# Bidirectional Mamba, gated MLP, cosine attention and feed-forward with adaptive conditioning

A Trainium2 kernel in raw Bass, and a series of changes to it. Each change is traced through the code, then its result is given.

The kernel runs four batches, each with 128 scan rows (64 states in two directions), then a gated MLP, normalised-key attention and a feed-forward layer. The Vector engine scans state tiles into two row slots of `states`. Pool weights them by rows of C that the sync queue spreads from DRAM, and PE sums them in PSUM. ACT produces decays, activations and exponentials, while the projections of the next direction or batch are prepared between scan rows. Every engine has its own hand-written queue, and counting semaphores with initial credits such as `WEIGH_CREDIT` and `TILE_CREDIT` order all shared buffers and banks.

## The inputs

The reference program's inputs, by name, type and shape:

~~~text
x: float32 [4, 512, 256]
cond_1024: float32 [4, 256]
L0_cond_adaln_mamba_w: float32 [256, 768]
L0_cond_adaln_mamba_b: float32 [768]
L0_cond_adaln_mlp_w: float32 [256, 768]
L0_cond_adaln_mlp_b: float32 [768]
L0_cond_mlp_w1: float32 [256, 512]
L0_cond_mlp_w2: float32 [256, 512]
L0_cond_mlp_w3: float32 [512, 256]
L0_cond_fwd_in_w: float32 [256, 1024]
L0_cond_fwd_xproj_w: float32 [512, 640]
L0_cond_fwd_dt_bias: float32 [512]
L0_cond_fwd_A_log: float32 [512, 64]
L0_cond_fwd_D: float32 [512]
L0_cond_fwd_out_w: float32 [512, 256]
L0_cond_bwd_in_w: float32 [256, 1024]
L0_cond_bwd_xproj_w: float32 [512, 640]
L0_cond_bwd_dt_bias: float32 [512]
L0_cond_bwd_A_log: float32 [512, 64]
L0_cond_bwd_D: float32 [512]
L0_cond_bwd_out_w: float32 [512, 256]
L1_cond_mat_qkv_w: float32 [768, 256]
L1_cond_q_bias: float32 [256]
L1_cond_v_bias: float32 [256]
L1_cond_scale_mul: float32 [1, 16, 1, 1]
L1_cond_proj_w: float32 [256, 256]
L1_cond_proj_b: float32 [256]
L1_cond_ada_w: float32 [1536, 256]
L1_cond_ada_b: float32 [1536]
L1_cond_fc1_w: float32 [1024, 256]
L1_cond_fc1_b: float32 [1024]
L1_cond_fc2_w: float32 [256, 1024]
L1_cond_fc2_b: float32 [256]
~~~

## The kernel

This version passes the check below. Parts that the changes do not touch are left out, as marked.

~~~python
from contextlib import ExitStack
import concourse.bass as bass
from concourse import mybir
F32 = mybir.dt.float32
BF16 = mybir.dt.bfloat16
ALU = mybir.AluOpType
ACT = mybir.ActivationFunctionType
AX = mybir.AxisListType
P = 128
B = 4
L = 512
D = 256
DI = 512
NS = 64
HID = 512
FF = 1024
H = 16
HD = D // H
TT = L // P
KD = D // P
KI = DI // P
KH = HID // P
KF = FF // P
LANE = 32
HG = P // LANE
NG = H // HG
STEPS = TT * NG
UNITS = TT * H
LEAD = 31
LEAD_BANKS = 6
S_BANKS = 3
T_BANKS = HG
S_STEP = 3
PERIODS = UNITS // HG
S_PERIODS = (UNITS - LEAD) // S_STEP
Q_MAX_PERIOD = {HG * g - 2: g for g in range(1, NG)}
LANES_PERIOD = {HG * (g + 1) + 1: g for g in range(NG - 1)}
TURN_PERIODS = sorted(list(Q_MAX_PERIOD) + list(LANES_PERIOD)) + [PERIODS]
PAIR = 2
PAIRS = KI // PAIR
ROWS = 4
TURNS = NS // ROWS
HALF = ROWS // 2
SLOTS = 2
BATCH_ROWS = 2 * NS
TILE_CREDIT = SLOTS * KI
WEIGH_CREDIT = HALF * PAIRS + 1
LN_BANK = 6
O_BANK = 4
Y_TURN_AT = (61, 62)
WARM = 5
QK_BANK = 4
TURN_BANK = 6
LATE_TURN_AT = {1: 1, 4: 2, 7: 3}
INFLOW_BANKS = 2
GUEST_BANK = 2
SUM_LAG = KI + 2
DT_CAP = 30.0
IN_AT = (0, 1, 2, 4, 5, 6, 8, 9, 10, 12, 13, 14, 16, 17, 18, 20)
TANH_AT = (3, 6, 8, 11, 14, 16, 19, 22)
C_AT = (21, 22, 24, 25)
C_COPY_AT = 26
DT_AT = ((27, 28, 29, 30), (34, 35, 36, 37), (38, 40, 41, 42), (43, 44, 45, 46))
DT_CAP_AT = (31, 38, 43, 47)
DT_EXP_AT = (33, 40, 45, 49)
DT_LOG_AT = (34, 41, 46, 50)
DT_READY_AT = (34, 41, 46, 50)
DTX_AT = (35, 42, 47, 51)
B_TOK_AT = (48, 49, 50, 51)
B_COPY_AT = 53
DTX_TURN_AT = (52, 55, 56, 58)
DTX_COPY_AT = (54, 57, 58, 60)
AHEAD_STATS_AT = (8, 9, 10, 11)
AHEAD_AGGR_AT = 12
AHEAD_VAR_AT = 13
AHEAD_POWER_AT = 14
AHEAD_NORM_AT = (16, 17, 18, 19)
AHEAD_TURN_AT = (23, 31)
AHEAD_SHIFT_AT = (25, 33)
EPS_MAMBA = 1e-5
EPS_LN = 1e-6
EPS_NORM = 1e-12
MAX_SCALE_MUL = 4.605170185988092
SHIFT, SCALE = 0, 1
GATE_MAMBA, GATE_MLP, GAMMA1, GAMMA2 = range(4)
Q_BIAS, V_BIAS, PROJ_B, FC2_B = range(4)
INPUTS = {
# ... lines 88 to 109 left out
def build(nc, inp, out):
    ctx = ExitStack()
    with ctx:
        def sb(name, shape, dtype=F32):
            return ctx.enter_context(nc.sbuf_tensor(name, shape, dtype))
        def sem(name):
            return ctx.enter_context(nc.semaphore(name))
# ... lines 117 to 167 left out
        c_spill = nc.dram_tensor("c_spill", [2 * B, TURNS, 2, HALF * L], F32).ap()
        gate_spill = nc.dram_tensor("gate_spill", [B, 4 * D], F32).ap()
# ... lines 170 to 201 left out
        banks = [ctx.enter_context(nc.psum_tensor(f"bank{i}", [P, 512], F32))[:] for i in range(8)]
# ... lines 203 to 220 left out
        pads_ready = sem("pads_ready")
        diag_ready = sem("diag_ready")
        cond_ready = sem("cond_ready")
        a_exp_done = sem("a_exp_done")
# ... lines 225 to 236 left out
        ln_rstd = sem("ln_rstd")
        ln_norm = sem("ln_norm")
        ln_turned = sem("ln_turned")
        ln_ready = sem("ln_ready")
# ... lines 241 to 270 left out
        scanned = sem("scanned")
        weighed = sem("weighed")
        summed = sem("summed")
        y_ready = sem("y_ready")
# ... lines 275 to 299 left out
        qk_inv_ready = sem("qk_inv_ready")
        qk_unit = sem("qk_unit")
        qk_turned = sem("qk_turned")
        qk_t_ready = sem("qk_t_ready")
# ... lines 304 to 320 left out
        FIRST = ["cond", "mod_w", "mod_b", "gate_w", "gate_b"]
        SSM = ["dt_b", "a_log", "d_skip", "out_w"]
        REST = ["w3", "qkv_w", "row_b", "scale_mul", "proj_w", "fc1_b"]
        home = dict(cond=cond[:], mod_w=mod_w, mod_b=mod_b[:], gate_w=gate_w, gate_b=gate_b, dt_b=dt_b[:], a_log=a_log[:],
                    d_skip=d_skip[:], out_w=out_w[:], w3=w3[:], qkv_w=qkv_w[:], row_b=row_b[:], scale_mul=scale_mul[:],
                    proj_w=proj_w[:], fc1_b=fc1_b[:])
        ROW_INPUTS = ("gate_b", "row_b", "scale_mul")
        def load(eng, name, signal):
            src = inp[name].partition_broadcast(P) if name in ROW_INPUTS else inp[name]
            if name == "scale_mul":
                src = inp[name][0, :].partition_broadcast(P)
            eng.dma_start(home[name], src).then_inc(signal, 16)
        RES = 4
# ... lines 334 to 336 left out
        def lead_last(bank):
            return max(u for u in range(LEAD) if u % LEAD_BANKS == bank)
        def score_slot(u):
            n = u - LEAD
            return n + sum(p < n // S_STEP for p in TURN_PERIODS)
        def turn_slot(p):
            return min(p + 1, S_PERIODS) * S_STEP + TURN_PERIODS.index(p)
        def score_bank(u):
            return banks[u % LEAD_BANKS] if u < LEAD else banks[score_slot(u) % S_BANKS]
        def turn_bank(p):
            return banks[turn_slot(p) % S_BANKS]
        def t_head(v):
            return (LEAD + v // HG * S_STEP + 2 + v % HG) % HG
        block = ctx.enter_context(nc.Block())
        @block.sync
        def _(sp):
# ... lines 353 to 356 left out
            def load_in(d, kc):
                sp.dma_start(in_w[:, kc, :], inp["in_w"][d][:, kc, :]).then_inc(in_loaded, 16)
            def load_xproj(d, kc):
                sp.dma_start(xproj_w[:, kc, :], inp["xproj_w"][d][:, kc, :]).then_inc(xproj_loaded, 16)
            def load_fc1(kc):
                sp.dma_start(fc1_w[:, kc, :], inp["fc1_w"][:, kc, :]).then_inc(fc1_loaded, 16)
            def load_w12(w):
                sp.dma_start(w12[:, w, :, :], inp["w12"][:, w, :, :]).then_inc(w12_loaded, 16)
            def spill(n):
                sp.wait_ge(c_t_ready, n + 1)
                sp.dma_start(c_spill[n:n + 1].rearrange("a m h (j l) -> (a m h j) l", l=L), c_t[:]).then_inc(c_spilled, 16)
            def spread_rows(b, r):
                n, m, half = b * 2 + r // NS, r % NS // ROWS, r % ROWS // HALF
                sp.wait_ge(weighed, (b * BATCH_ROWS + r - HALF) * PAIRS + WEIGH_CREDIT)
                sp.dma_start(c_rows[:, half, :, :].rearrange("p j l -> p (j l)"),
                             c_spill[n:n + 1, m, half, :].partition_broadcast(P)).then_inc(c_loaded[half], 16)
            for kc in range(KD):
                load_in(0, kc)
            for kc in range(KI):
                load_xproj(0, kc)
            for name in SSM:
                load(sp, name, ssm_loaded)
            for name in REST:
                load(sp, name, rest_loaded)
            sp.wait_ge(gate_ready, 4 * B)
            sp.dma_start(gate_spill.rearrange("b d -> (b d)").unsqueeze(0),
                         gate_all[0:1, :, :, :].rearrange("p b g d -> p (b g d)")).then_inc(gate_spilled, 16)
            sp.wait_ge(gate_spilled, 16)
            spill(0)
            sp.wait_ge(in_mm, 2 * KI)
            for kc in range(KD):
                load_in(1, kc)
            sp.wait_ge(b_tok_mm, 1)
            for kc in range(KI):
                load_xproj(1, kc)
            def batch(b, last):
                for r in range(0, BATCH_ROWS, HALF):
                    d, at = r // NS, r % NS
                    if at == 0:
                        sp.wait_ge(c_spilled, (b * 2 + d + 1) * 16)
                    spread_rows(b, r)
                    if d == 0 and at == 2:
                        sp.dma_start(x_in[:], x_rows[b]).then_inc(x_loaded, 16)
                    if d == 0 and at == 4 and not last:
                        sp.dma_start(x_ahead[:], x_rows[b + 1]).then_inc(ahead_loaded, 16)
                    if d == 0 and at == 6:
                        sp.dma_start(gate[:].rearrange("p g d -> p (g d)"),
                                     gate_spill[b:b + 1, :].rearrange("b d -> (b d)").partition_broadcast(P)).then_inc(gate_loaded, 16)
                    if d == 0 and at == 40 and b:
                        load(sp, "w3", w3_loaded)
                    if at == 30 and (d == 0 or not last):
                        spill(b * 2 + d + 1)
                    if at == 24 and (d == 0 or not last):
                        sp.wait_ge(in_mm, (b * 2 + d + 2) * 2 * KI)
                    if at in (24, 26):
                        if d == 0 and not last:
                            load_in(0, (at - 24) // HALF)
                        elif (d == 0) == last:
                            load_fc1((at - 24) // HALF)
                    if at == 54 and (d == 0 or not last):
                        sp.wait_ge(b_tok_mm, b * 2 + d + 2)
                    if at in (54, 56, 58, 60) and d == 0 and not last:
                        load_xproj(0, (at - 54) // HALF)
                    if at in (54, 56) and (d == 0) == last:
                        load_w12((at - 54) // HALF)
                sp.wait_ge(mlp_mm, (b + 1) * 2 * KH)
                sp.dma_start(fc2_w, inp["fc2_w"]).then_inc(fc2_loaded, 16)
                if not last:
                    sp.wait_ge(lanes_turned, (b + 1) * NG)
                    sp.wait_ge(fc1_mm, (b + 1) * KF)
                    for kc in range(KD):
                        load_in(1, kc)
                    sp.wait_ge(res_mm, (b + 1) * RES * TT)
                    for kc in range(KI):
                        load_xproj(1, kc)
                sp.wait_ge(res_copied, (b + 1) * 3 * TT)
                sp.dma_start(out_rows[b], x_out[:]).then_inc(out_stored, 16)
            for b in range(B):
                batch(b, b == B - 1)
            sp.wait_ge(out_stored, 16 * (B + 1))
        @block.gpsimd
        def _(pool):
            pool.memset(ident[:], 0.0).then_inc(ident_zero, 1)
            pool.wait_ge(ident_zero, 1)
            pool.affine_select(out=ident[:], in_=ident[:], compare_op=ALU.not_equal, fill=1.0, base=0,
                               pattern=[[-1, P]], channel_multiplier=1).then_inc(ident_ready, 1)
            pool.wait_ge(ident_ready, 1)
            pool.wait_ge(ssm_loaded, 16 * len(SSM))
            for d in range(2):
                for k in range(KI):
                    pool.tensor_scalar(d_diag[:, d, k, :], ident[:], d_skip[:, d, k:k + 1], None,
                                       ALU.mult).then_inc(diag_ready, 1)
            pool.memset(qk_scale[:, H:2 * H], -1.0).then_inc(sign_ready, 1)
            pool.memset(minus_half[:], -0.5).then_inc(half_ready, 1)
            pool.wait_ge(half_ready, 1)
            pool.sem_inc(weighed, WEIGH_CREDIT)
            def prepare(n, d, s):
                if s in DTX_AT:
                    k = DTX_AT.index(s)
                    pool.wait_ge(dt_ready, n * KI + k + 1)
                    pool.tensor_tensor(dtx[:, k, :], dt[:, d, k, :], xs[:, k, :], ALU.mult).then_inc(dtx_ready, 1)
            def look_ahead(b, s):
                if s == AHEAD_POWER_AT:
                    pool.wait_ge(ahead_var, b + 1)
                    pool.tensor_tensor(rstd[:], var_eps[:], minus_half[:].to_broadcast([P, TT]), ALU.pow).then_inc(ahead_power, 1)
            def weigh(b, r):
                pool.wait_ge(c_loaded[r % ROWS // HALF], (b * 2 * TURNS + r // ROWS + 1) * 16)
                c_row = c_rows[:, r % ROWS // HALF, r % HALF, :].unsqueeze(1).to_broadcast([P, PAIR, L])
                for h in range(PAIRS if r < BATCH_ROWS - 1 else PAIRS - 1):
                    at = r % SLOTS * KI + h * PAIR
                    pair = states[:, at:at + PAIR, :]
                    pool.wait_ge(scanned, (b * BATCH_ROWS + r) * KI + (h + 1) * PAIR + TILE_CREDIT)
                    pool.tensor_tensor(pair, pair, c_row, ALU.mult).then_inc(weighed, 1)
            for s in range(NS):
                look_ahead(0, s)
            for s in range(NS):
                prepare(0, 0, s)
            def batch(b, last):
                for r in range(BATCH_ROWS):
                    d, s = r // NS, r % NS
                    weigh(b, r)
                    if d == 0 or not last:
                        prepare(b * 2 + d + 1, 1 - d, s)
                    if d == 0 and not last:
                        look_ahead(b + 1, s)
                pool.wait_ge(weighed_last, (b + 1) * PAIR)
                pool.wait_ge(weighed, (b + 1) * BATCH_ROWS * PAIRS - 1 + WEIGH_CREDIT)
                pool.sem_inc(weighed, 1)
                pool.wait_ge(gate_loaded, (b + 1) * 16)
                pool.wait_ge(rest_loaded, 16 * len(REST))
                pool.wait_ge(w3_loaded, b * 16)
                pool.tensor_tensor(w3[:], w3[:], gate[:, GATE_MLP, :].unsqueeze(1).to_broadcast([P, KH, D]),
                                   ALU.mult).then_inc(w3_gated, 1)
                pool.wait_ge(y_ready, (b + 1) * 2 * TT)
                pool.memset(qk_pad[:], 0.0).then_inc(pads_zero, 1)
                pool.wait_ge(pads_zero, b + 1)
                key_lanes = qk_pad[:, :, NG:2 * NG, :].rearrange("p t g (h e) -> p t (g h) e", e=LANE)
                pool.memset(key_lanes[:, :, :, HD:HD + 1], -1.0).then_inc(pads_ready, 1)
                pool.memset(v_ones, 1.0).then_inc(ones_ready, 1)
                pool.wait_ge(res_ready, (b + 1) * TT)
                pool.tensor_tensor(proj_g, proj_w[:], gate[:, GAMMA1, :].unsqueeze(1).to_broadcast([P, KD, D]),
                                   ALU.mult).then_inc(proj_gated, 1)
                for i, (g, bias) in enumerate([(GAMMA1, PROJ_B), (GAMMA2, FC2_B)]):
                    pool.tensor_tensor(bias_g[:, i, :], row_b[0:1, bias, :], gate[0:1, g, :], ALU.mult).then_inc(proj_gated, 1)
                pool.wait_ge(fc2_loaded, (b + 1) * 16)
                pool.tensor_tensor(fc2_w, fc2_w, gate[:, GAMMA2, :].unsqueeze(1).to_broadcast([P, KF, D]),
                                   ALU.mult).then_inc(fc2_gated, 1)
            for b in range(B):
                batch(b, b == B - 1)
        @block.scalar
        def _(act):
            act.wait_ge(first_loaded, 16 * len(FIRST))
            act.activation(silu_cond[:], cond[:], ACT.Silu).then_inc(cond_ready, 1)
            act.wait_ge(ssm_loaded, 16 * len(SSM))
            act.activation(a_exp[:], a_log[:], ACT.Exp).then_inc(a_exp_done, 1)
            act.wait_ge(cap_ready, 1)
            act.activation(qk_scale[:, 0:H], scale_cap[:], ACT.Exp).then_inc(q_scale_ready, 1)
            def ln(b, i):
                n = (b * 3 + i - 1) * TT
                def shift(t):
                    act.wait_ge(ln_turned, n + t + 1)
                    for f in range(KD):
                        act.activation(h_t[:, f, t * P:(t + 1) * P], banks[LN_BANK + t % 2][:, f * P:(f + 1) * P], ACT.Identity,
                                       bias=mod[:, i, SHIFT, f, b:b + 1], scale=mod[:, i, SCALE, f, b:b + 1]).then_inc(ln_ready, 1)
                for t in range(TT):
                    act.wait_ge(ln_var, n + t + 1)
                    act.activation(std[:, t:t + 1], var_eps[:, t:t + 1], ACT.Sqrt).then_inc(ln_std, 1)
                    if t:
# ... lines 525 to 528 left out
            def copy_rows(b, i, t):
                if i:
                    act.activation(x_of[i + 1][:, t, :], banks[t][:, 0:D], ACT.Copy).then_inc(res_copied, 1)
# ... lines 532 to 534 left out
            def prepare(n, d, s):
                if s in TANH_AT:
                    m = TANH_AT.index(s)
                    if m == 0:
                        act.preload_act_table_set("exp_and_others")
                    act.wait_ge(in_mm, n * 2 * KI + m + 1)
                    if m >= KI:
                        act.wait_ge(in_ready, n * 2 * KI + m - KI + 1)
                    act.activation(part[:, m % KI, :], guest[m % 2], ACT.Tanh).then_inc(tanh_ready, 1)
                if s in DT_EXP_AT:
                    k = DT_EXP_AT.index(s)
                    if k == 0:
                        act.preload_act_table_set("natural_log_exp_and_others")
                    act.wait_ge(dt_capped, n * KI + k + 1)
                    act.activation(part[:, k, :], part[:, k, :], ACT.Exp).then_inc(dt_exp, 1)
                if s in DT_LOG_AT:
                    k = DT_LOG_AT.index(s)
                    act.wait_ge(dt_exp, n * KI + k + 1)
                    act.activation(part[:, k, :], part[:, k, :], ACT.Ln, bias=1.0).then_inc(dt_log, 1)
                if s == B_COPY_AT:
                    act.wait_ge(b_tok_mm, n + 1)
                    act.activation(b_tok[:, d, :, :].rearrange("p t s -> p (t s)"), guest[1][:, 0:TT * NS],
                                   ACT.Copy).then_inc(b_tok_ready, 1)
                if s in DTX_COPY_AT:
                    k = DTX_COPY_AT.index(s)
                    act.wait_ge(dtx_turned, n * KI + k + 1)
                    act.activation(dtx_tok[:, d, :, k * P:(k + 1) * P], guest[k % 2].rearrange("p (t c) -> p t c", c=P),
                                   ACT.Copy).then_inc(dtx_tok_ready, 1)
            def look_ahead(b, s):
                if s == AHEAD_SHIFT_AT[1]:
                    act.wait_ge(ahead_turned, (b + 1) * KD)
                    act.activation(h_ssm[:, 1, :], guest[0], ACT.Identity, bias=mod[:, 0, SHIFT, 1, b:b + 1],
                                   scale=mod[:, 0, SCALE, 1, b:b + 1]).then_inc(h_high_ready, 1)
            def feed_scan(b, r):
                row = b * BATCH_ROWS + r
                d, s = r // NS, r % NS
                if s == 0:
# ... lines 572 to 576 left out
                for t in range(TT - 1):
                    act.activation(inflow_tok[:, r % SLOTS, t, :], dtx_tok[:, d, t, :], ACT.Copy, scale=b_tok[:, d, t, s:s + 1])
                act.activation(b_diag[:, r % SLOTS, :], ident[:], ACT.Copy,
                               scale=b_tok[:, d, TT - 1, s:s + 1]).then_inc(inflow_tok_ready, 1)
                for k in range(KI):
# ... lines 582 to 586 left out
            for s in range(NS):
                prepare(0, 0, s)
            act.wait_ge(gate_spilled, 16)
            def batch(b, last):
                for r in range(BATCH_ROWS):
                    d, s = r // NS, r % NS
                    if r == TANH_AT[0]:
# ... lines 594 to 611 left out
                def root(t):
                    act.wait_ge(norm_sq_ready, b * TT + t + 1)
                    act.activation(norm[:, t, :], norm_sq[:, t, :], ACT.Sqrt).then_inc(norm_ready, 1)
# ... lines 615 to 627 left out
                def lanes(g):
                    act.wait_ge(pv_mm, (b * NG + g + 1) * TT)
                    act.activation(o_lanes[:, g, :], banks[7], ACT.Copy).then_inc(lanes_ready, 1)
                act.wait_ge(q_max_turned, b * NG + 1)
                act.activation(q_t[:, 0, :], banks[7], ACT.Copy).then_inc(q_max_ready, 1)
                for v in range(UNITS):
                    g, at = v // STEPS, v % STEPS
                    act.wait_ge(scores_t_mm, b * UNITS + v + 1)
                    if v >= len(probs_t):
                        act.wait_ge(pv_mm, b * NG * TT + (v - len(probs_t)) // HG + 1)
                    act.activation(probs_t[v % len(probs_t)], banks[S_BANKS + v % T_BANKS], ACT.Exp,
                                   scale=-1.0).then_inc(probs_t_ready, 1)
                    if g and at == HG - 1:
# ... lines 641 to 654 left out
        def _(pe):
            pe.wait_ge(ident_ready, 1)
            pe.wait_ge(first_loaded, 16 * len(FIRST))
            pe.wait_ge(cond_ready, 1)
            pe.sem_inc(inflow_turned, TILE_CREDIT)
# ... lines 660 to 669 left out
            for b in range(B):
                for g in range(4):
# ... lines 672 to 675 left out
                    for kc in range(KD):
                        last = pe.matmul(banks[1 + u % 4][:, 0:D], c[:, kc, b:b + 1].to_broadcast([P, P]),
                                         gate_w[:, kc, g, :], start=(kc == 0), stop=(kc == KD - 1))
                    last.then_inc(gate_mm, 1)
            pe.wait_ge(gate_ready, 4 * B)
            pe.wait_ge(mod_ready, 2)
            pe.wait_ge(a_ready, 1)
            pe.wait_ge(ssm_loaded, 16 * len(SSM))
            pe.wait_ge(diag_ready, 2 * KI)
            def ln_turn(b, i, t):
                n = (b * 3 + i - 1) * TT + t
                pe.wait_ge(ln_norm, n + 1)
                if t > 1:
                    pe.wait_ge(ln_ready, (n - 1) * KD)
                for f in range(KD):
                    last = pe.transpose(banks[LN_BANK + t % 2][:, f * P:(f + 1) * P], x_norm[:, t, f * P:(f + 1) * P], ident[:])
                last.then_inc(ln_turned, 1)
            def ln_wait(b, i, t):
                pe.wait_ge(ln_ready, ((b * 3 + i - 1) * TT + t + 1) * KD)
            def ln(b, i):
                for t in range(TT):
                    ln_turn(b, i, t)
                ln_wait(b, i, TT - 1)
            def halves(to, lhs, rhs, h, start, stop):
                out = None
                for half in h:
                    c = slice(half * L // 2, (half + 1) * L // 2)
                    out = pe.matmul(to[:, c], lhs, rhs[:, c], start=start and half == 0, stop=stop, skip_group_check=True)
                return out
            def prepare(n, d, s, h=(0, 1), ahead=None, first=False):
                if s in IN_AT:
                    at = IN_AT.index(s)
# ... lines 708 to 776 left out
            def look_ahead(b, s, n):
                if s in AHEAD_TURN_AT:
                    f = AHEAD_TURN_AT.index(s)
                    if f == 0:
                        pe.wait_ge(ahead_norm, (b + 1) * TT)
                    if n is not None:
                        if f == 0:
                            pe.wait_ge(in_ready, (n + 1) * 2 * KI)
                        else:
                            pe.wait_ge(c_t_ready, n + 1)
                    for t in range(TT):
                        last = pe.transpose(guest[1 - f][:, t * P:(t + 1) * P], x_norm[:, t, f * P:(f + 1) * P], ident[:])
                    last.then_inc(ahead_turned, 1)
# ... lines 790 to 800 left out
            def sum_up(b, r, k):
                if r == BATCH_ROWS - 1 and k >= PAIR:
                    pe.wait_ge(weighed_last, b * PAIR + k - PAIR + 1)
                elif k % PAIR == 0:
                    pe.wait_ge(weighed, (b * BATCH_ROWS + r) * PAIRS + k // PAIR + 1 + WEIGH_CREDIT)
                for t in range(TT):
                    last = pe.matmul(banks[KI + t][:, k * P:(k + 1) * P], states[:, r % SLOTS * KI + k, t * P:(t + 1) * P],
# ... lines 808 to 847 left out
            def project(d, t):
                for k in range(KI):
                    last = pe.matmul(banks[t][:, 0:D], y_chan[d][:, k, t * P:(t + 1) * P], out_w[:, d, k, :],
                                     start=(d == 0 and k == 0), stop=(d == 1 and k == KI - 1))
                if d == 1:
                    last.then_inc(res_mm, 1)
            def turn_high(b, t):
                pe.wait_ge(y_ready, (b * 2 + 1) * TT + t + 1)
                for k in range(KI):
                    last = pe.transpose(banks[KI + t][:, k * P:(k + 1) * P], y_tok[:, 1, t, k * P:(k + 1) * P], ident[:])
                last.then_inc(y_turned, 1)
            def add_rows(t, x, bias=None):
                pe.matmul(banks[t][:, 0:D], ident[:], x[:, t, :], start=True, stop=False)
                if bias is not None:
                    pe.matmul(banks[t][:, 0:D], ident[0:1, 0:1].to_broadcast([1, P]), bias_g[:, bias, :], start=False, stop=False)
            def residual_tile(t, lhs, rhs, steps):
                for c in range(steps):
                    last = pe.matmul(banks[t][:, 0:D], lhs(c, t), rhs(c), start=False, stop=(c == steps - 1))
                last.then_inc(res_mm, 1)
# ... lines 867 to 870 left out
            def batch(b, last):
# ... lines 872 to 878 left out
                sum_up(b, r - 1, 3)
                pe.wait_ge(scanned, ((b + 1) * BATCH_ROWS - 1) * KI + 3 + TILE_CREDIT)
                pe.wait_ge(y_low_ready, (b + 1) * KI)
                project(0, 0)
# ... lines 883 to 896 left out
                ln(b, 1)
                pe.wait_ge(rest_loaded, 16 * len(REST))
                pe.wait_ge(w12_loaded, 32 * (b + 1))
                for m in range(KH):
# ... lines 901 to 929 left out
                for w in range(WARM):
                    pe.matmul(banks[TURN_BANK + 1], ident[:], qkv_w[:, w % KD, 0:2 * D], start=True, stop=True)
                def turn_heads(g):
                    for i in range(2):
                        if g:
                            pe.wait_ge(qk_t_ready, b * (2 * NG - 1) + 2 * (g - 1) + i)
                        for t in range(TT):
                            pe.wait_ge(qk_unit, b * TT + t + 1)
                            last = pe.transpose(banks[TURN_BANK + i][:, t * P:(t + 1) * P], qk_pad[:, t, i * NG + g, :], ident[:])
                        last.then_inc(qk_turned, 1)
                turn_heads(0)
# ... lines 941 to 968 left out
                def turn_q_max(g, to):
                    pe.wait_ge(neg_ready, b * UNITS + (g + 1) * STEPS)
                    for t in range(TT):
                        last = pe.transpose(to[:, t * P:(t + 1) * P], qk_pad[:, t, g, :], ident[:])
                    last.then_inc(q_max_turned, 1)
                def scores_t(v):
# ... lines 975 to 986 left out
                def weigh(j):
# ... lines 988 to 991 left out
                    for v in range(j * HG, (j + 1) * HG):
                        i = t_head(v)
                        last = pe.matmul(banks[7][i * LANE:(i + 1) * LANE, :], v_ones[:, kt, g * HG + i, :],
                                         probs_t[v % len(probs_t)], start=(kt == 0),
                                         stop=(kt == TT - 1), tile_position=(0, i * LANE))
                    last.then_inc(pv_mm, 1)
                def turn_lanes(g, to):
                    pe.wait_ge(lanes_ready, b * NG + g + 1)
                    for t in range(TT):
                        last = pe.transpose(to[:, t * P:(t + 1) * P], o_lanes[:, g, t * P:(t + 1) * P], ident[:])
                    last.then_inc(lanes_turned, 1)
                for u in range(LEAD):
# ... lines 1004 to 1034 left out
                for t in range(TT):
                    for f in range(KD):
                        last = pe.transpose(banks[O_BANK + f][:, t * P:(t + 1) * P], o_rows[:, t, f * P:(f + 1) * P], ident[:])
                last.then_inc(o_turned, 1)
                pe.wait_ge(proj_gated, (b + 1) * 3)
# ... lines 1040 to 1062 left out
        def _(dve):
            dve.wait_ge(first_loaded, 16 * len(FIRST))
            dve.wait_ge(mod_mm, 1)
            dve.tensor_tensor(mod[:].rearrange("p i w f b -> p (i w f) b"),
                              banks[0][:, 0:16 * B].rearrange("p (g b) -> p g b", b=B),
                              mod_b[:].rearrange("p i w f -> p (i w f)").unsqueeze(2).to_broadcast([P, 16, B]),
                              ALU.add).then_inc(mod_sum, 1)
            dve.wait_ge(mod_sum, 1)
            one_plus = mod[:, :, SCALE, :, :].rearrange("p i f b -> p i (f b)")
            dve.tensor_scalar(one_plus, one_plus, 1.0, None, ALU.add).then_inc(mod_ready, 1)
            dve.wait_ge(mod_ready, 1)
            ssm_mod = mod[:, 0, :, :, :].rearrange("p w f b -> p (w f b)")
            dve.tensor_scalar(ssm_mod, ssm_mod, 0.5, None, ALU.mult).then_inc(mod_ready, 1)
            for b in range(B):
                for g in range(4):
                    u = b * 4 + g
                    dve.wait_ge(gate_mm, u + 1)
                    dve.tensor_tensor(gate_all[:, b, g, :], banks[1 + u % 4][:, 0:D], gate_b[:, g, :],
                                      ALU.add).then_inc(gate_ready, 1)
            dve.wait_ge(a_exp_done, 1)
            dve.tensor_scalar(a_neg[:], a_exp[:], -1.0, None, ALU.mult).then_inc(a_ready, 1)
            dve.wait_ge(rest_loaded, 16 * len(REST))
            dve.tensor_scalar(scale_cap[:], scale_mul[:], MAX_SCALE_MUL, None, ALU.min).then_inc(cap_ready, 1)
            dve.wait_ge(gate_ready, 4 * B)
            dve.wait_ge(mod_ready, 2)
            dve.wait_ge(q_scale_ready, 1)
            dve.wait_ge(sign_ready, 1)
            dve.sem_inc(scanned, TILE_CREDIT)
            def spread(b, i, t, eps):
                n = (b * 3 + i) * TT + t
                dve.wait_ge(ln_stat, n + 1)
                dve.bn_aggr(mean_var[:, t, :], stats[:, t, :]).then_inc(ln_aggr, 1)
                dve.wait_ge(ln_aggr, n + 1)
                dve.tensor_scalar(var_eps[:, t:t + 1], mean_var[:, t, 1:2], eps, None, ALU.add).then_inc(ln_var, 1)
            def normalise(b, i, t, x):
                n = (b * 3 + i) * TT + t
                dve.wait_ge(ln_std, n + 1)
                dve.reciprocal(rstd[:, t:t + 1], std[:, t:t + 1]).then_inc(ln_rstd, 1)
                dve.wait_ge(ln_rstd, n + 1)
                dve.tensor_scalar(x_norm[:, t, :], x, mean_var[:, t, 0:1], rstd[:, t:t + 1],
                                  ALU.subtract, ALU.mult).then_inc(ln_norm, 1)
            def gated_ln(b, g, eps):
                for t in range(TT):
                    n = b * TT + t
                    dve.wait_ge(res_mm, b * RES * TT + t + 1)
                    dve.tensor_tensor(gated[:, t, :], banks[t][:, 0:D], gate[:, g, :], ALU.mult).then_inc(res_gated, 1)
                    if t:
                        spread(b, 0, t - 1, eps)
                    dve.wait_ge(res_gated, n + 1)
                    dve.tensor_tensor(x_ssm[:, t, :], x_in[:, t, :], gated[:, t, :], ALU.add).then_inc(res_ready, 1)
                    if t:
                        normalise(b, 0, t - 1, x_ssm[:, t - 1, :])
                    dve.wait_ge(res_ready, n + 1)
                    dve.bn_stats(stats[:, t, :], x_ssm[:, t, :]).then_inc(ln_stat, 1)
                spread(b, 0, TT - 1, eps)
                normalise(b, 0, TT - 1, x_ssm[:, TT - 1, :])
            def summed_ln(b, i, eps):
                for t in range(TT):
                    dve.wait_ge(res_mm, (b * RES + i) * TT + t + 1)
                    dve.bn_stats(stats[:, t, :], banks[t][:, 0:D]).then_inc(ln_stat, 1)
                    if t:
                        normalise(b, i, t - 1, banks[t - 1][:, 0:D])
                    spread(b, i, t, eps)
                normalise(b, i, TT - 1, banks[TT - 1][:, 0:D])
            def prepare(n, d, s):
                if s in TANH_AT:
                    m = TANH_AT.index(s)
                    dve.wait_ge(tanh_ready, n * 2 * KI + m + 1)
                    to = xs[:, m, :] if m < KI else silu_z[:, d, m - KI, :]
                    dve.scalar_tensor_tensor(to, part[:, m % KI, :], 1.0, guest[m % 2], ALU.add, ALU.mult).then_inc(in_ready, 1)
                if s == C_COPY_AT:
                    dve.wait_ge(c_mm, n + 1)
                    dve.tensor_copy(c_t[:], guest[0][0:NS, :]).then_inc(c_t_ready, 1)
                if s in DT_CAP_AT:
                    k = DT_CAP_AT.index(s)
                    dve.wait_ge(dt_mm, n * KI + k + 1)
                    dve.tensor_scalar(part[:, k, :], guest[(k + 1) % 2], dt_b[:, d, k:k + 1], DT_CAP,
                                      ALU.add, ALU.min).then_inc(dt_capped, 1)
                if s in DT_READY_AT:
                    k = DT_READY_AT.index(s)
                    dve.wait_ge(dt_log, n * KI + k + 1)
                    dve.scalar_tensor_tensor(dt[:, d, k, :], guest[(k + 1) % 2], dt_b[:, d, k:k + 1], part[:, k, :],
                                             ALU.add, ALU.max).then_inc(dt_ready, 1)
            def look_ahead(b, s):
                if s in AHEAD_STATS_AT:
                    t = AHEAD_STATS_AT.index(s)
                    if t == 0:
                        dve.wait_ge(ahead_loaded, (b + 1) * 16)
                    dve.bn_stats(stats[:, t, :], x_ahead[:, t, :]).then_inc(ahead_stat, 1)
                if s == AHEAD_AGGR_AT:
                    dve.wait_ge(ahead_stat, (b + 1) * TT)
                    for t in range(TT):
                        dve.bn_aggr(mean_var[:, t, :], stats[:, t, :]).then_inc(ahead_aggr, 1)
                if s == AHEAD_VAR_AT:
                    dve.wait_ge(ahead_aggr, (b + 1) * TT)
                    dve.tensor_scalar(var_eps[:], mean_var[:, :, 1], EPS_MAMBA, None, ALU.add).then_inc(ahead_var, 1)
                if s in AHEAD_NORM_AT:
                    t = AHEAD_NORM_AT.index(s)
                    if t == 0:
                        dve.wait_ge(ahead_power, b + 1)
                    dve.scalar_tensor_tensor(x_norm[:, t, :], x_ahead[:, t, :], mean_var[:, t, 0:1],
                                             rstd[:, t:t + 1].to_broadcast([P, D]), ALU.subtract,
                                             ALU.mult).then_inc(ahead_norm, 1)
                if s == AHEAD_SHIFT_AT[0]:
                    dve.wait_ge(ahead_turned, b * KD + 1)
                    dve.tensor_scalar(h_ssm[:, 0, :], guest[1], mod[:, 0, SCALE, 0, b:b + 1],
                                      mod[:, 0, SHIFT, 0, b:b + 1], ALU.mult, ALU.add).then_inc(h_low_ready, 1)
            def scan_row(b, r, tiles):
                row = b * BATCH_ROWS + r
                time = slice(None, None, -1) if r // NS else slice(None)
                for k in tiles:
                    dve.wait_ge(decay_ready, row * KI + k + 1)
# ... lines 1175 to 1177 left out
                    dve.tensor_tensor_scan(states[:, slot, time], decay[:, slot, time],
                                           banks[k % INFLOW_BANKS][:, time], 0.0, ALU.mult, ALU.add).then_inc(scanned, 1)
            def gate_rows(b, d):
                dve.wait_ge(summed, (b * 2 + d + 1) * NS * KI + TILE_CREDIT)
                for t in range(TT):
                    dve.tensor_tensor(y_tok[:, d, t, :], banks[KI + t], silu_z[:, d, t, :], ALU.mult).then_inc(y_ready, 1)
            for s in range(NS):
                look_ahead(0, s)
            for s in range(NS):
                prepare(0, 0, s)
            def batch(b, last):
                for r in range(BATCH_ROWS):
                    d, s = r // NS, r % NS
                    scan_row(b, r, range(0, PAIR))
# ... lines 1192 to 1200 left out
                    if d == 1 and s == 0:
                        gate_rows(b, 0)
                r = BATCH_ROWS - 1
                dve.wait_ge(c_loaded[r % ROWS // HALF], (b + 1) * 2 * TURNS * 16)
                dve.wait_ge(scanned, (b + 1) * BATCH_ROWS * KI + TILE_CREDIT)
                for k in range(PAIR, KI):
                    tile = states[:, r % SLOTS * KI + k, :]
                    dve.tensor_tensor(tile, tile, c_rows[:, r % ROWS // HALF, r % HALF, :], ALU.mult).then_inc(weighed_last, 1)
                gate_rows(b, 1)
                dve.wait_ge(x_loaded, (b + 1) * 16)
# ... lines 1211 to 1213 left out
                for m in range(KH):
                    dve.wait_ge(mlp_silu, b * KH + m + 1)
                    dve.wait_ge(mlp_mm, (b * KH + m + 1) * 2)
                    dve.tensor_tensor(ab[:, m, :], banks[4 + m], silu_a[:, m, :], ALU.mult).then_inc(mlp_ready, 1)
                summed_ln(b, 1, EPS_LN)
                dve.wait_ge(ones_ready, b + 1)
                def sum_squares(t):
                    dve.wait_ge(sq_ready, b * TT + t + 1)
                    dve.tensor_reduce(norm_sq[:, t, :], qk_sq[:, t, :].rearrange("p (h e) -> p h e", e=HD), AX.X,
                                      ALU.add).then_inc(norm_sq_ready, 1)
                def unit(t):
                    dve.wait_ge(norm_ready, b * TT + t + 1)
                    dve.tensor_scalar(norm_max[:, t, :], norm[:, t, :], EPS_NORM, None, ALU.max).then_inc(norm_max_ready, 1)
                    dve.wait_ge(norm_max_ready, b * TT + t + 1)
                    dve.reciprocal(norm_inv[:, t, :], norm_max[:, t, :]).then_inc(norm_inv_ready, 1)
                    dve.wait_ge(norm_inv_ready, b * TT + t + 1)
                    dve.tensor_tensor(norm_inv[:, t, :], norm_inv[:, t, :], qk_scale[:], ALU.mult).then_inc(qk_inv_ready, 1)
                    dve.wait_ge(qk_inv_ready, b * TT + t + 1)
                    pad = qk_pad[:, t, :, :].rearrange("p g (h e) -> p (g h) e", e=LANE)
                    dve.tensor_tensor(pad[:, :, 0:HD], qk[:, t, :].rearrange("p (h e) -> p h e", e=HD),
                                      norm_inv[:, t, :].unsqueeze(2).to_broadcast([P, 2 * H, HD]),
                                      ALU.mult).then_inc(qk_unit, 1)
                dve.wait_ge(pads_ready, b + 1)
                for t in range(TT):
# ... lines 1238 to 1252 left out
                def least(u):
                    t, g, i = u % STEPS // HG, u // STEPS, u % HG
                    dve.wait_ge(scores_mm, b * UNITS + u + 1)
                    lane = i * LANE + HD
                    dve.tensor_reduce(qk_pad[:, t, g, lane:lane + 1], score_bank(u), AX.X,
                                      ALU.min).then_inc(neg_ready, 1)
                def divide(g, at):
                    o = at.rearrange("p (t i e) -> p t i e", t=TT, e=LANE)
                    dve.wait_ge(lanes_turned, b * NG + g + 1)
                    dve.reciprocal(sum_inv[:, g % 2, :, :], o[:, :, :, HD]).then_inc(sum_inv_ready, 1)
                    dve.wait_ge(sum_inv_ready, b * NG + g + 1)
                    dve.tensor_tensor(o_rows[:, :, g * HG * HD:(g + 1) * HG * HD].rearrange("p t (i e) -> p t i e", e=HD),
                                      o[:, :, :, 0:HD], sum_inv[:, g % 2, :, :].unsqueeze(3).to_broadcast([P, TT, HG, HD]),
                                      ALU.mult).then_inc(o_ready, 1)
                for u in range(LEAD):
                    least(u)
# ... lines 1269 to 1284 left out
def kernel(**inputs):
# ... lines 1286 to 1289 left out
    def cut(w):
        return w.reshape(-1, P, *w.shape[1:]).swapaxes(0, 1)
    mamba_w, mlp_w, ada_w = a["L0_cond_adaln_mamba_w"], a["L0_cond_adaln_mlp_w"], a["L1_cond_ada_w"].T
    mamba_b, mlp_b, ada_b = a["L0_cond_adaln_mamba_b"], a["L0_cond_adaln_mlp_b"], a["L1_cond_ada_b"]
    def col(w, i):
        return w[..., i * D:(i + 1) * D]
# ... lines 1296 to 1301 left out
    def both(name):
        return np.stack([cut(a[f"L0_cond_{d}_{name}"]) for d in ("fwd", "bwd")], 1)
# ... lines 1304 to 1328 left out
    for name, shape in INPUTS.items():
        arrays[f"in_{name}"] = np.ascontiguousarray(laid[name]).reshape(shape)
        aps[name] = nc.dram_tensor(f"in_{name}", shape, F32, kind="ExternalInput").ap()
    out = nc.dram_tensor("out", [B, L, D], F32, kind="ExternalOutput").ap()
# ... lines 1333 to 1336 left out
~~~

## The check

Each version is built for the chip and then run in the instruction-level simulator with its race detector on. The run must end, and the outputs must be finite and agree with the reference within bounds. A version can fail by a data race (a PSUM bank conflict among them), a semaphore race, a deadlock, NaN or inf, wrong values, a read of memory that it has not written, or a refusal by the build. The simulator fills memory that was never written with NaN and refuses most reads of bytes that still belong to an earlier tile.

## Change 1, to the kernel above

~~~diff
--- before.py
+++ after.py
@@ -480,7 +480,6 @@
                     if d == 0 and not last:
                         look_ahead(b + 1, s)
                 pool.wait_ge(weighed_last, (b + 1) * PAIR)
-                pool.wait_ge(weighed, (b + 1) * BATCH_ROWS * PAIRS - 1 + WEIGH_CREDIT)
                 pool.sem_inc(weighed, 1)
                 pool.wait_ge(gate_loaded, (b + 1) * 16)
                 pool.wait_ge(rest_loaded, 16 * len(REST))
@@ -494,6 +493,7 @@
                 pool.memset(key_lanes[:, :, :, HD:HD + 1], -1.0).then_inc(pads_ready, 1)
                 pool.memset(v_ones, 1.0).then_inc(ones_ready, 1)
                 pool.wait_ge(res_ready, (b + 1) * TT)
+                pool.wait_ge(qk_unit, (b + 1) * TT)
                 pool.tensor_tensor(proj_g, proj_w[:], gate[:, GAMMA1, :].unsqueeze(1).to_broadcast([P, KD, D]),
                                    ALU.mult).then_inc(proj_gated, 1)
                 for i, (g, bias) in enumerate([(GAMMA1, PROJ_B), (GAMMA2, FC2_B)]):
@@ -1099,8 +1099,8 @@
                 dve.wait_ge(ln_std, n + 1)
                 dve.reciprocal(rstd[:, t:t + 1], std[:, t:t + 1]).then_inc(ln_rstd, 1)
                 dve.wait_ge(ln_rstd, n + 1)
-                dve.tensor_scalar(x_norm[:, t, :], x, mean_var[:, t, 0:1], rstd[:, t:t + 1],
-                                  ALU.subtract, ALU.mult).then_inc(ln_norm, 1)
+                dve.scalar_tensor_tensor(x_norm[:, t, :], x, mean_var[:, t, 0:1], rstd[:, t:t + 1].to_broadcast([P, D]),
+                                         ALU.subtract, ALU.mult).then_inc(ln_norm, 1)
             def gated_ln(b, g, eps):
                 for t in range(TT):
                     n = b * TT + t
~~~

The change drops the Pool queue's wait on `weighed` before its `sem_inc(weighed, 1)`, adds a `qk_unit` wait before the write of `proj_g`, and makes `normalise` use `scalar_tensor_tensor`. Two things are to be checked: whether each `weighed` count that `sum_up` and `spread_rows` await implies the finished multiplies it stands for, and whether `normalise` still writes the same `x_norm` from ordered, legal operands.

Pool gives `weighed` a credit of `WEIGH_CREDIT` = 5 and one count per finished pair multiply. Row 126 of batch 0 brings 258 and 259, row 127's single Pool pair brings 260, and `pool.sem_inc(weighed, 1)` stands for the pair that the Vector engine multiplies. `sum_up` for row 126, k = 2, awaits 252 + 1 + 1 + 5 = 259.

The Trainium skill's page "PSUM — Partial Sum Buffer" says the sequencer waits only until earlier instructions are dispatched, not complete. The remaining guard, `weighed_last`, counts row 127's tiles 2 and 3, which lie in `states` slots 6 and 7; row 126 uses slots 0 to 3. Their `c_rows` load awaited only 253. At 258, with both later multiplies running, the `sem_inc` makes 259, and PE reads slots 2 and 3 while Pool rewrites them. Increment and wait are unordered.

`normalise` still awaits `ln_rstd` and computes (x - mean) * rstd. Its operands start at partition 0 and only `x` can be in PSUM, so that place holds.

Verdict: it fails with a semaphore race.

Result: the version failed with a semaphore race.

~~~text
SemaphoreRace: Pool (I-1416) increments semaphore 169:weighed from 260 to 261 and is not ordered after PE (I-17436)'s wait for it >= 259, which can be met by Pool (I-1411) (incremented it to 259) and also by this update: on hardware the wait may pass after either.
~~~

## Change 2, to the kernel above

~~~diff
--- before.py
+++ after.py
@@ -396,6 +396,8 @@
                         sp.wait_ge(c_spilled, (b * 2 + d + 1) * 16)
                     spread_rows(b, r)
                     if d == 0 and at == 2:
+                        if b == 0:
+                            sp.wait_ge(gate_spilled, 16)
                         sp.dma_start(x_in[:], x_rows[b]).then_inc(x_loaded, 16)
                     if d == 0 and at == 4 and not last:
                         sp.dma_start(x_ahead[:], x_rows[b + 1]).then_inc(ahead_loaded, 16)
@@ -440,12 +442,6 @@
             pool.wait_ge(ident_zero, 1)
             pool.affine_select(out=ident[:], in_=ident[:], compare_op=ALU.not_equal, fill=1.0, base=0,
                                pattern=[[-1, P]], channel_multiplier=1).then_inc(ident_ready, 1)
-            pool.wait_ge(ident_ready, 1)
-            pool.wait_ge(ssm_loaded, 16 * len(SSM))
-            for d in range(2):
-                for k in range(KI):
-                    pool.tensor_scalar(d_diag[:, d, k, :], ident[:], d_skip[:, d, k:k + 1], None,
-                                       ALU.mult).then_inc(diag_ready, 1)
             pool.memset(qk_scale[:, H:2 * H], -1.0).then_inc(sign_ready, 1)
             pool.memset(minus_half[:], -0.5).then_inc(half_ready, 1)
             pool.wait_ge(half_ready, 1)
@@ -469,6 +465,12 @@
                     pool.tensor_tensor(pair, pair, c_row, ALU.mult).then_inc(weighed, 1)
             for s in range(NS):
                 look_ahead(0, s)
+            pool.wait_ge(ident_ready, 1)
+            pool.wait_ge(ssm_loaded, 16 * len(SSM))
+            for d in range(2):
+                for k in range(KI):
+                    pool.tensor_scalar(d_diag[:, d, k, :], ident[:], d_skip[:, d, k:k + 1], None,
+                                       ALU.mult).then_inc(diag_ready, 1)
             for s in range(NS):
                 prepare(0, 0, s)
             def batch(b, last):
@@ -494,6 +496,7 @@
                 pool.memset(key_lanes[:, :, :, HD:HD + 1], -1.0).then_inc(pads_ready, 1)
                 pool.memset(v_ones, 1.0).then_inc(ones_ready, 1)
                 pool.wait_ge(res_ready, (b + 1) * TT)
+                pool.wait_ge(qk_unit, (b + 1) * TT)
                 pool.tensor_tensor(proj_g, proj_w[:], gate[:, GAMMA1, :].unsqueeze(1).to_broadcast([P, KD, D]),
                                    ALU.mult).then_inc(proj_gated, 1)
                 for i, (g, bias) in enumerate([(GAMMA1, PROJ_B), (GAMMA2, FC2_B)]):
@@ -1099,8 +1102,8 @@
                 dve.wait_ge(ln_std, n + 1)
                 dve.reciprocal(rstd[:, t:t + 1], std[:, t:t + 1]).then_inc(ln_rstd, 1)
                 dve.wait_ge(ln_rstd, n + 1)
-                dve.tensor_scalar(x_norm[:, t, :], x, mean_var[:, t, 0:1], rstd[:, t:t + 1],
-                                  ALU.subtract, ALU.mult).then_inc(ln_norm, 1)
+                dve.scalar_tensor_tensor(x_norm[:, t, :], x, mean_var[:, t, 0:1], rstd[:, t:t + 1].to_broadcast([P, D]),
+                                         ALU.subtract, ALU.mult).then_inc(ln_norm, 1)
             def gated_ln(b, g, eps):
                 for t in range(TT):
                     n = b * TT + t
~~~

The change moves the `d_diag` products after `look_ahead(0, s)` on the Pool queue, adds waits on `gate_spilled` and `qk_unit`, and makes `normalise` use `scalar_tensor_tensor`. Two things are to be checked: whether `ahead_var` can be reached without any work that waits for `diag_ready`, and whether `qk_unit` reaches `(b + 1) * TT` without needing `proj_gated` or `fc2_gated`.

Pool's `look_ahead(0, s)` awaits `ahead_var` at s = 14, ahead of the eight `d_diag` products. On the Vector engine `ahead_var` comes at s = 13; `ahead_turned`, which needs PE beyond `diag_ready`, is awaited only at s = 25. The Vector preamble takes `mod_mm` and `gate_mm` from PE work ahead of `pe.wait_ge(diag_ready, 2 * KI)`, and `sign_ready` from an earlier Pool memset. The first printed `x_ahead` load follows `spread_rows(0, 4)`, which needs `weighed` 9 against a credit of 5, so batch 0's own load must precede those multiplies, in the lines left out at the sync queue's head. No circle forms.

On PE, `turn_heads(0)` awaits `qk_unit` up to b * TT + 4 = (b + 1) * TT and stands ahead of `pe.wait_ge(proj_gated, (b + 1) * 3)`. `fc2_w` serves the feed-forward behind attention. Pool signals `pads_ready` and `ones_ready` before the new wait, so `unit` can finish.

`gate_spilled` was already awaited before `spill(0)`. `normalise` keeps its `ln_rstd` wait and formula; its inputs start at partition 0.

Verdict: it passes the check.

Result: the version passed the check.

## Change 3, on top of change 2

~~~diff
--- before.py
+++ after.py
@@ -396,8 +396,6 @@
                         sp.wait_ge(c_spilled, (b * 2 + d + 1) * 16)
                     spread_rows(b, r)
                     if d == 0 and at == 2:
-                        if b == 0:
-                            sp.wait_ge(gate_spilled, 16)
                         sp.dma_start(x_in[:], x_rows[b]).then_inc(x_loaded, 16)
                     if d == 0 and at == 4 and not last:
                         sp.dma_start(x_ahead[:], x_rows[b + 1]).then_inc(ahead_loaded, 16)
@@ -442,6 +440,12 @@
             pool.wait_ge(ident_zero, 1)
             pool.affine_select(out=ident[:], in_=ident[:], compare_op=ALU.not_equal, fill=1.0, base=0,
                                pattern=[[-1, P]], channel_multiplier=1).then_inc(ident_ready, 1)
+            pool.wait_ge(ident_ready, 1)
+            pool.wait_ge(ssm_loaded, 16 * len(SSM))
+            for d in range(2):
+                for k in range(KI):
+                    pool.tensor_scalar(d_diag[:, d, k, :], ident[:], d_skip[:, d, k:k + 1], None,
+                                       ALU.mult).then_inc(diag_ready, 1)
             pool.memset(qk_scale[:, H:2 * H], -1.0).then_inc(sign_ready, 1)
             pool.memset(minus_half[:], -0.5).then_inc(half_ready, 1)
             pool.wait_ge(half_ready, 1)
@@ -465,12 +469,6 @@
                     pool.tensor_tensor(pair, pair, c_row, ALU.mult).then_inc(weighed, 1)
             for s in range(NS):
                 look_ahead(0, s)
-            pool.wait_ge(ident_ready, 1)
-            pool.wait_ge(ssm_loaded, 16 * len(SSM))
-            for d in range(2):
-                for k in range(KI):
-                    pool.tensor_scalar(d_diag[:, d, k, :], ident[:], d_skip[:, d, k:k + 1], None,
-                                       ALU.mult).then_inc(diag_ready, 1)
             for s in range(NS):
                 prepare(0, 0, s)
             def batch(b, last):
@@ -496,7 +494,6 @@
                 pool.memset(key_lanes[:, :, :, HD:HD + 1], -1.0).then_inc(pads_ready, 1)
                 pool.memset(v_ones, 1.0).then_inc(ones_ready, 1)
                 pool.wait_ge(res_ready, (b + 1) * TT)
-                pool.wait_ge(qk_unit, (b + 1) * TT)
                 pool.tensor_tensor(proj_g, proj_w[:], gate[:, GAMMA1, :].unsqueeze(1).to_broadcast([P, KD, D]),
                                    ALU.mult).then_inc(proj_gated, 1)
                 for i, (g, bias) in enumerate([(GAMMA1, PROJ_B), (GAMMA2, FC2_B)]):
~~~

The change moves the `d_diag` products back before the Pool queue's `look_ahead(0, s)` and removes the waits on `gate_spilled` before the `x_in` load and on `qk_unit` before `proj_g`. Two things are to be checked: whether the remaining waits order the write of `proj_g` after every earlier access to its bytes, and whether `d_diag` is computed from completed `ident` and `d_skip` without a circular wait.

Pool writes `proj_g` behind `pool.wait_ge(res_ready, (b + 1) * TT)`. `gated_ln` gives four `res_ready` counts a batch, each after `res_mm` reaches `b * RES * TT + t + 1`, which `project(1, t)` signals. PE's use of the previous `proj_g` lies in batch b - 1, earlier on PE, and the Trainium skill's page "TensorE: Matmul & The Clock Gate" states that matmuls complete in program order, so it is over. The Pool and sync lines now stand exactly as printed in the kernel above. Only `normalise` differs from it: it reads the same `x`, `mean_var` and `rstd` and writes the same `x_norm` under the same waits, adding no access to these bytes.

For `d_diag`, Pool awaits `ident_ready` after `affine_select`, and `ssm_loaded` at 16 * 4 = 64, the full count of the four `SSM` loads. The sync queue issues those after `load_in` and `load_xproj`, which wait for nothing. Pool's earlier wait is on its own `ident_zero`. The eight products meet PE's `diag_ready` of 2 * KI = 8, so there is no circle.

Verdict: it passes the check.

Result: the version passed the check.

## Change 4, on top of change 3

~~~diff
--- before.py
+++ after.py
@@ -494,6 +494,7 @@
                 pool.memset(key_lanes[:, :, :, HD:HD + 1], -1.0).then_inc(pads_ready, 1)
                 pool.memset(v_ones, 1.0).then_inc(ones_ready, 1)
                 pool.wait_ge(res_ready, (b + 1) * TT)
+                pool.wait_ge(qk_unit, (b + 1) * TT)
                 pool.tensor_tensor(proj_g, proj_w[:], gate[:, GAMMA1, :].unsqueeze(1).to_broadcast([P, KD, D]),
                                    ALU.mult).then_inc(proj_gated, 1)
                 for i, (g, bias) in enumerate([(GAMMA1, PROJ_B), (GAMMA2, FC2_B)]):
~~~

The change adds a Pool-queue wait for `qk_unit` to reach `(b + 1) * TT` between the `res_ready` wait and the write of `proj_g`. Two things are to be checked: whether everything that `unit` needs in a batch can finish before `proj_gated` and `fc2_gated` are signalled, and whether `qk_unit` rises by exactly `TT` in each batch.

`unit` waits for `norm_ready`, which `root` on ACT gives after `norm_sq_ready`, which `sum_squares` gives on the Vector engine. Pool's share, the `weighed` counts, `w3_gated`, `pads_ready` and `ones_ready` included, is issued ahead of the new wait. On PE, `turn_heads(0)` itself awaits all four `qk_unit` counts of the batch, so the PE work that feeds `unit` stands ahead of it. `pe.wait_ge(proj_gated, (b + 1) * 3)` comes after `turn_heads(0)`, the scores and the transposes of `o_rows`. `fc2_gated` marks the scaled weights of the feed-forward layer behind that projection. Neither signal is needed for `unit`, so the wait closes no circle.

Each `unit(t)` ends in one `.then_inc(qk_unit, 1)`, and its inner waits count `b * TT + t + 1`, one call per tile. For t = 0 to 3 the count goes from 4b to 4b + 4 = (b + 1) * TT, the number `turn_heads(0)` awaits at t = 3. Batch b + 1's increments follow that batch's own wait on `pads_ready`, whose Pool memset is queued behind this wait, so they cannot meet it early.

Verdict: it passes the check.

Result: the version passed the check.

## Change 5, to the kernel above

~~~diff
--- before.py
+++ after.py
@@ -494,6 +494,7 @@
                 pool.memset(key_lanes[:, :, :, HD:HD + 1], -1.0).then_inc(pads_ready, 1)
                 pool.memset(v_ones, 1.0).then_inc(ones_ready, 1)
                 pool.wait_ge(res_ready, (b + 1) * TT)
+                pool.wait_ge(qk_unit, (b + 1) * TT)
                 pool.tensor_tensor(proj_g, proj_w[:], gate[:, GAMMA1, :].unsqueeze(1).to_broadcast([P, KD, D]),
                                    ALU.mult).then_inc(proj_gated, 1)
                 for i, (g, bias) in enumerate([(GAMMA1, PROJ_B), (GAMMA2, FC2_B)]):
~~~

The change makes the Pool queue wait, after `res_ready` and before it writes `proj_g`, until `qk_unit` has reached `(b + 1) * TT`. Two things are to be checked: whether no step leading to the batch's last `qk_unit` increment depends on Pool work queued behind the new wait, and whether the threshold equals the increments that `unit` has made by the end of that batch's normalisation.

Behind the new wait in Pool's batch stand the `proj_g` and `bias_g` products, the `fc2_w` product, and then the next batch. Ahead of it are `w3_gated`, `pads_ready` and `ones_ready`, the last two being awaited by the Vector queue before `unit`. Within the normalisation, `sum_squares` gives `norm_sq_ready`, `root` on ACT gives `norm_ready`, and `unit` follows. PE reaches `pe.wait_ge(proj_gated, (b + 1) * 3)` only after `turn_heads(0)`, which needs the batch's four `qk_unit` counts, so PE's inputs to `unit` are issued earlier. The gated `fc2_w` belongs to the feed-forward, which follows the attention projection. No step toward the last count needs Pool work held back here.

`unit` increments `qk_unit` once per tile, with inner waits at `b * TT + t + 1`. After t = 3 the total is 4b + 4 = (b + 1) * TT: 4, 8, 12 and 16 over the batches. Further increments need the next batch's `pads_ready`, signalled by a Pool memset behind this wait, so the threshold is met only by this batch's `unit`.

Verdict: it passes the check.

Result: the version passed the check.
